# A change to a kernel

A Trainium2 kernel in Tile. Each change is traced through the code before it is run; then its result is given, and at the end why.

## The inputs

From the reference program:

~~~python
kernel_name = 'mk_seq_postln_d1_jaxref_r4_c802eb'
_drawn_inputs = setup_inputs
def setup_inputs(seed: int=0):
    np.random.seed(seed)
    _w = jnp.asarray
    def _L0_attn_setup():
        import jax, jax.numpy as jnp
        import numpy as np
        import math
        D_MODEL = 512
        NUM_HEADS = 16
        HEAD_DIM = D_MODEL // NUM_HEADS
        key = jax.random.key(seed)
        k_x, k_wqkv, k_bqkv, k_wo, k_bo = jax.random.split(key, 5)
        B, S = (2, 512)
        scale = 1.0 / math.sqrt(D_MODEL)
        return {'x': jax.random.normal(k_x, (B, S, D_MODEL), dtype=jnp.float32), 'w_qkv': jax.random.normal(k_wqkv, (3 * D_MODEL, D_MODEL), dtype=jnp.float32) * scale, 'b_qkv': jax.random.normal(k_bqkv, (3 * D_MODEL,), dtype=jnp.float32) * 0.01, 'w_out': jax.random.normal(k_wo, (D_MODEL, D_MODEL), dtype=jnp.float32) * scale, 'b_out': jax.random.normal(k_bo, (D_MODEL,), dtype=jnp.float32) * 0.01}
    _L0_attn_in = _L0_attn_setup()
    def _L0_ffn_setup():
        import jax, jax.numpy as jnp
        import numpy as np
        @jax.custom_vjp
        def ste_sign(x):
            return jnp.sign(x)
        def _ste_fwd(x):
            return (jnp.sign(x), None)
        def _ste_bwd(_, g):
            return (g,)
        ste_sign.defvjp(_ste_fwd, _ste_bwd)
        D_MODEL = 512
        D_HIDDEN = 2048
        key = jax.random.key(seed)
        k_x, k_up, k_dn = jax.random.split(key, 3)
        x = jax.random.normal(k_x, (2, 512, D_MODEL), dtype=jnp.float32)
        up_weight = jax.random.normal(k_up, (D_HIDDEN, D_MODEL), dtype=jnp.float32) * 0.02
        down_weight = jax.random.normal(k_dn, (D_MODEL, D_HIDDEN), dtype=jnp.float32) * 0.02
        up_scale = jnp.ones((D_HIDDEN,), dtype=jnp.float32)
        down_scale = jnp.ones((D_MODEL,), dtype=jnp.float32)
        output_scale = jnp.ones((1,), dtype=jnp.float32)
        return {'x': x, 'up_weight': up_weight, 'down_weight': down_weight, 'up_scale': up_scale, 'down_scale': down_scale, 'output_scale': output_scale}
    _L0_ffn_in = _L0_ffn_setup()
    _d = {'L0_attn_x': _L0_attn_in['x'], 'L0_attn_w_qkv': _L0_attn_in['w_qkv'], 'L0_attn_b_qkv': _L0_attn_in['b_qkv'], 'L0_attn_w_out': _L0_attn_in['w_out'], 'L0_attn_b_out': _L0_attn_in['b_out'], 'L0_ffn_up_weight': _L0_ffn_in['up_weight'], 'L0_ffn_down_weight': _L0_ffn_in['down_weight'], 'L0_ffn_up_scale': _L0_ffn_in['up_scale'], 'L0_ffn_down_scale': _L0_ffn_in['down_scale'], 'L0_ffn_output_scale': _L0_ffn_in['output_scale']}
    _x0 = _d['L0_attn_x']
    _d['L0_attn_x'] = jax.random.normal(jax.random.fold_in(jax.random.key(seed), 1), (2, 1024, 512), dtype=_x0.dtype)
    del _x0
    return _d
def setup_inputs(seed=0):
    import zlib
    import numpy as np
    out = dict(_drawn_inputs(seed))
    spreads = {'L0_ffn_up_scale': (1.0, 0.2), 'L0_ffn_down_scale': (1.0, 0.2)}
    factors = {'L0_attn_b_qkv': 6.112, 'L0_attn_b_out': 6.961}
    for name, (base, spread) in spreads.items():
        noise = np.random.default_rng([zlib.crc32(name.encode()), seed]).standard_normal(out[name].shape)
        drawn = base * np.exp(spread * noise) if base else spread * noise
        out[name] = jnp.asarray(drawn.astype(out[name].dtype))
    for name, factor in factors.items():
        out[name] = (out[name] * factor).astype(out[name].dtype)
    return out
~~~

## The kernel

This version passes the check below.

~~~python
import math
from contextlib import ExitStack
import concourse.bass as bass
import concourse.tile as tile
from concourse import mybir
from concourse.bass import ts
from concourse.masks import make_identity
from concourse._compat import with_exitstack
F32 = mybir.dt.float32
F32R = mybir.dt.float32r
AF = mybir.ActivationFunctionType
ALU = mybir.AluOpType
AX = mybir.AxisListType
PSUM = bass.MemoryType.PSUM
P = 128
EPS = 1e-5
MASKED = -3.0e38
@with_exitstack
def kernel_body(
    ctx: ExitStack,
    tc: tile.TileContext,
    x: bass.AP,
    xT: bass.AP,
    w_qkvT: bass.AP,
    b_qkvP: bass.AP,
    b_v: bass.AP,
    w_outT: bass.AP,
    b_out: bass.AP,
    up_wT: bass.AP,
    down_wT: bass.AP,
    up_scaleP: bass.AP,
    down_scale: bass.AP,
    output_scale: bass.AP,
    out: bass.AP,
    B: int,
    H: int,
):
    nc = tc.nc
    NT, D = x.shape
    F = up_wT.shape[1]
    S = NT // B
    HD = D // H
    NC = D // P
    HPC = P // HD
    NQ = S // P
    NFC = F // P
    TB = 512
    TPB = TB // P
    scale = 1.0 / math.sqrt(HD)
    NU = HPC
    const = ctx.enter_context(tc.tile_pool(name="const", bufs=1))
    ident = const.tile([P, P], F32, tag="ident", name="ident")
    make_identity(nc, ident)
    mask = const.tile([P, P], F32, tag="mask", name="mask")
    nc.gpsimd.memset(mask, 0.0)
    nc.gpsimd.affine_select(
        out=mask,
        in_=mask,
        compare_op=ALU.is_ge,
        fill=MASKED,
        base=0,
        pattern=[[-1, P]],
        channel_multiplier=1,
    )
    epst = const.tile([P, 1], F32, tag="eps", name="epst")
    nc.gpsimd.memset(epst, EPS)
    bqk = const.tile([P, b_qkvP.shape[1]], F32, tag="bqk", name="bqk")
    nc.gpsimd.dma_start(bqk, b_qkvP)
    ups = const.tile([P, NFC], F32, tag="ups", name="ups")
    nc.gpsimd.dma_start(ups, up_scaleP)
    osc = const.tile([P, 1], F32, tag="osc", name="osc")
    nc.gpsimd.dma_start(osc, output_scale.to_broadcast([P, 1]))
    bo = const.tile([P, D], F32, tag="bo", name="bo")
    nc.gpsimd.dma_start(bo, b_out.to_broadcast([P, D]))
    x1 = [const.tile([P, NQ, D], F32, tag=f"x1_{b}", name=f"x1_{b}") for b in range(B)]
    with ExitStack() as c1:
        right = c1.enter_context(ExitStack())
        wp = right.enter_context(tc.tile_pool(name="wqkv", bufs=2, side="right"))
        xp = right.enter_context(tc.tile_pool(name="xT", bufs=1, side="right"))
        hl = right.enter_context(tc.tile_pool(name="halves", bufs=1, side="right"))
        kq = c1.enter_context(tc.tile_pool(name="stacks", bufs=2))
        vp = c1.enter_context(tc.tile_pool(name="v", bufs=2))
        wop = c1.enter_context(tc.tile_pool(name="wout", bufs=1))
        pbuf = c1.enter_context(tc.tile_pool(name="probs", bufs=4))
        ptb = c1.enter_context(tc.tile_pool(name="probsT", bufs=4))
        sm = c1.enter_context(tc.tile_pool(name="small", bufs=6))
        rows = c1.enter_context(tc.tile_pool(name="rows", bufs=1))
        ap = c1.enter_context(tc.tile_pool(name="atT", bufs=1))
        p_sc = c1.enter_context(tc.tile_pool(name="p_sc", bufs=2, space=PSUM))
        p_t = c1.enter_context(tc.tile_pool(name="p_t", bufs=2, space=PSUM))
        p_o = c1.enter_context(tc.tile_pool(name="p_o", bufs=1, space=PSUM))
        p_f = c1.enter_context(tc.tile_pool(name="p_f", bufs=1, space=PSUM))
        load = {"DVE": 0.0, "ACT": 0.0}
        def evict(out, in_, n):
            cost = {"DVE": 60 + n / 0.96, "ACT": 170 + n / 1.2}
            e = min(load, key=lambda k: load[k] + cost[k])
            load[e] += cost[e]
            if e == "DVE":
                nc.vector.tensor_copy(out, in_)
            else:
                nc.scalar.copy(out, in_)
        xts, weights, made = {}, {}, {}
        def load_x(b):
            t = xp.tile([P, NC, S], F32, tag="xT", name=f"xT_{b}")
            for c in range(NC):
                for t0 in range(0, S, TB):
                    nc.sync.dma_start(
                        t[:, c, t0 : t0 + TB], xT[ts(c, P), b * S + t0 : b * S + t0 + TB]
                    )
            xts[b] = t
        def load_w(b, e):
            w = wp.tile([P, NC, 3, P], F32, tag="w", name=f"w_{b}_{e}")
            for n in (1, 0, 2):
                nc.scalar.dma_start(
                    w[:, :, n, :],
                    w_qkvT[:, n * D + e * P : n * D + (e + 1) * P].rearrange(
                        "(c p) f -> p c f", p=P
                    ),
                )
            weights[b, e] = w
        def project(b, e):
            if e == 0:
                load_x(b)
            load_w(b, e)
            xt, w = xts[b], weights.pop((b, e))
            stacks = []
            for n in (1, 0):
                hi = hl.tile([P, S], F32R, tag="hi", name=f"hi_{b}_{e}_{n}")
                lo = hl.tile([P, S], F32R, tag="lo", name=f"lo_{b}_{e}_{n}")
                for t0 in range(0, S, TB):
                    ps = p_f.tile([P, TB], F32, tag="f", name=f"ps_{b}_{e}_{n}_{t0}")
                    for c in range(NC):
                        nc.tensor.matmul(
                            ps,
                            lhsT=w[:, c, n, :],
                            rhs=xt[:, c, t0 : t0 + TB],
                            start=(c == 0),
                            stop=(c == NC - 1),
                        )
                        if c < NC - 1:
                            yield 4
                    full = hl.tile([P, TB], F32, tag="full", name=f"full_{b}_{e}_{n}_{t0}", bufs=2)
                    bias = bqk[:, n * NC + e : n * NC + e + 1]
                    if n == 0:
                        nc.vector.tensor_scalar(full, ps, bias, scale, ALU.add, ALU.mult)
                    else:
                        nc.scalar.activation(full, ps, AF.Identity, bias=bias)
                    h = hi[:, t0 : t0 + TB]
                    nc.gpsimd.tensor_copy(h, full)
                    nc.gpsimd.tensor_tensor(
                        lo[:, t0 : t0 + TB], full, h.bitcast(F32), ALU.subtract
                    )
                    yield 4
                st = kq.tile([P, NU, S], F32R, tag=f"st{n}", name=f"st_{b}_{e}_{n}")
                for g in range(4):
                    half = (hi, lo)[g % 2 if n else g // 2]
                    for u in range(NU):
                        nc.sync.dma_start(
                            st[ts(g, HD), u, :].bitcast(F32), half[ts(u, HD), :].bitcast(F32)
                        )
                stacks.append(st)
            v = vp.tile([P, NQ, P], F32, tag="v", name=f"v_{b}_{e}")
            for t0 in range(0, NQ, 4):
                ps = p_f.tile([P, 4, P], F32, tag="f", name=f"ps_{b}_{e}_v_{t0}")
                for t in range(4):
                    for c in range(NC):
                        nc.tensor.matmul(
                            ps[:, t, :],
                            lhsT=xt[:, c, ts(t0 + t, P)],
                            rhs=w[:, c, 2, :],
                            start=(c == 0),
                            stop=(c == NC - 1),
                        )
                        if (t, c) != (3, NC - 1):
                            yield 1
                evict(v[:, t0 : t0 + 4, :], ps, 4 * P)
                yield 1
            made[b, e] = (stacks[1], stacks[0], v)
        PROJECT = 2 * 2 * NC * 4 + NQ * NC
        wout = wop.tile([P, NC, D], F32, tag="wout", name="wout")
        class Unit:
            def __init__(self, b, e, i, heads):
                self.e, self.i, self.heads = e, i, heads
                self.n = f"{b}_{e}_{i}_{heads[0]}"
                self.N, self.W = (i + 1) * P, 2 * TB // len(heads)
                self.q4, self.k4, self.v = made[b, e]
            def scores(self):
                i, N, W, n, G = self.i, self.N, self.W, self.n, len(self.heads)
                sc = p_sc.tile([P, 2 * TB], F32, tag="sc", name=f"sc_{n}")
                for j, u in enumerate(self.heads):
                    for k0 in range(0, N, TB):
                        k1 = min(k0 + TB, N)
                        nc.tensor.matmul(
                            sc[:, j * W + k0 : j * W + k1],
                            lhsT=self.q4[:, u, ts(i, P)],
                            rhs=self.k4[:, u, k0:k1],
                            start=True,
                            stop=True,
                        )
                        if (j, k1) != (G - 1, N):
                            yield
                sc3 = sc.rearrange("p (g w) -> p g w", g=G)
                nc.vector.tensor_tensor(
                    sc3[:, :, ts(i, P)],
                    sc3[:, :, ts(i, P)],
                    mask[:, None, :].to_broadcast([P, G, P]),
                    ALU.add,
                )
                nm = sm.tile([P, G], F32, tag="nm", name=f"nm_{n}")
                nc.vector.tensor_reduce(nm, sc3[:, :, :N], AX.X, ALU.max, negate=True)
                pr = pbuf.tile([P, 2 * TB], F32, tag="pr", name=f"pr_{n}")
                sums = sm.tile([P, G], F32, tag="sums", name=f"sums_{n}")
                for j in range(G):
                    nc.scalar.activation(
                        pr[:, j * W : j * W + N],
                        sc[:, j * W : j * W + N],
                        AF.Exp,
                        bias=nm[:, j : j + 1],
                        accum_out=sums[:, j : j + 1],
                    )
                nc.vector.reciprocal(sums, sums)
                for j in range(G):
                    nc.gpsimd.tensor_scalar(
                        pr[:, j * W : j * W + N],
                        pr[:, j * W : j * W + N],
                        sums[:, j : j + 1],
                        1.0,
                        ALU.mult,
                        ALU.mult,
                    )
                self.pr = pr
                load["DVE"] += 400 + G * (P + N) / 0.96
                load["ACT"] += G * (390 + N / 1.2)
                yield
            def transposes(self):
                n, W = self.n, self.W
                blocks = [
                    j * W + k * P for j in range(len(self.heads)) for k in range(self.i + 1)
                ]
                pt = self.pt = ptb.tile([P, 8, P], F32, tag="pt", name=f"pt_{n}")
                for g in range(0, len(blocks), 4):
                    some = blocks[g : g + 4]
                    tp = p_t.tile([P, 4, P], F32, tag="tp", name=f"tp_{n}_{g}")
                    for k, at in enumerate(some):
                        nc.tensor.transpose(tp[:, k, :], self.pr[:, at : at + P], ident)
                        if k < len(some) - 1:
                            yield
                    m = len(some)
                    evict(pt[:, g : g + m, :], tp[:, :m, :], m * P)
                    yield
        class Step:
            def __init__(self, b, e, i, groups):
                self.b, self.e, self.i = b, e, i
                self.units = [Unit(b, e, i, g) for g in groups]
                self.cost = 128 * sum(len(g) for g in groups) * (i + 1)
            def values(self):
                b, e, i = self.b, self.e, self.i
                if self.units[0].heads[0] == 0:
                    po[b, e, i] = p_o.tile([P, P], F32, tag="po", name=f"po_{b}_{e}_{i}")
                to, v = po[b, e, i], self.units[0].v
                each = [
                    (u, x.pt, j * (i + 1))
                    for x in self.units
                    for j, u in enumerate(x.heads)
                ]
                for k in range(i + 1):
                    for u, pt, at in each:
                        nc.tensor.matmul(
                            to[ts(u, HD), :],
                            lhsT=v[:, k, ts(u, HD)],
                            rhs=pt[:, at + k, :],
                            start=(k == 0),
                            stop=(k == i),
                        )
                if self.units[-1].heads[-1] == NU - 1:
                    nc.vector.tensor_scalar(
                        atT[b][:, e, ts(i, P)],
                        po.pop((b, e, i)),
                        bqk[:, 2 * NC + e : 2 * NC + e + 1],
                        None,
                        ALU.add,
                    )
                    if e == NC - 1:
                        out_of_heads.append(output(b, i))
        po, atT, out_of_heads, mv = {}, {}, [], {}
        def output(b, i):
            xb = rows.tile([P, D], F32, tag="xb", name=f"xb_{b}_{i}")
            nc.sync.dma_start(xb, x[ts(b * NQ + i, P), :])
            nc.gpsimd.tensor_tensor(xb, xb, bo, ALU.add)
            yield 4
            py = p_f.tile([P, D], F32, tag="f", name=f"py_{b}_{i}")
            for c in range(NC):
                nc.tensor.matmul(
                    py,
                    lhsT=atT[b][:, c, ts(i, P)],
                    rhs=wout[:, c, :],
                    start=(c == 0),
                    stop=(c == NC - 1),
                )
                if c < NC - 1:
                    yield 4
            y = x1[b][:, i, :]
            nc.vector.tensor_tensor(y, py, xb, ALU.add)
            st = sm.tile([P, 6], F32, tag="st", name=f"st_{b}_{i}")
            nc.vector.bn_stats(st, y)
            nc.vector.bn_aggr(mv[b][:, i, :], st)
            if i == NQ - 1:
                m, yb = mv[b], x1[b]
                rs = sm.tile([P, NQ], F32, tag="rs", name=f"rs_{b}")
                nc.scalar.activation(rs, m[:, :, 1], AF.Sqrt, bias=epst)
                nc.vector.reciprocal(rs, rs)
                for t in range(NQ):
                    nc.vector.tensor_scalar(
                        yb[:, t, :],
                        yb[:, t, :],
                        m[:, t, 0:1],
                        rs[:, t : t + 1],
                        ALU.subtract,
                        ALU.mult,
                    )
            yield 4
        chunks = [(b, e) for b in range(B) for e in range(NC)]
        HALVES = {0: [[[0, 1, 2, 3]]], 1: [[[0, 1, 2, 3]]]}
        HALVES |= {i: [[[0, 1]], [[2, 3]]] for i in (2, 3)}
        HALVES |= {i: [[[0], [1]], [[2], [3]]] for i in range(4, NQ)}
        ALL = 128 * NU * NQ * (NQ + 1) / 2
        filler, owed = iter(()), 0.0
        def fill(budget):
            nonlocal owed
            owed += budget
            while owed > 0:
                if out_of_heads:
                    got = next(out_of_heads[0], None)
                    if got is None:
                        out_of_heads.pop(0)
                        continue
                else:
                    got = next(filler, None)
                    if got is None:
                        owed = 0.0
                        return
                owed -= got
        def between(first, second, budget):
            a, z = list(first), list(second)
            n = max(len(a), len(z), 1)
            done = [0, 0]
            for k in range(n):
                for s, gens in enumerate((a, z)):
                    want = (k + 1) * len(gens) // n
                    while done[s] < want:
                        gens[done[s]]()
                        done[s] += 1
                fill(budget / n)
        def products(gen, n):
            return [lambda: next(gen)] * n
        def run(step, before, budget):
            n = max(len(step.units) if step else 0, len(before.units) if before else 0)
            for k in range(n):
                a, z = [], []
                if step and k < len(step.units):
                    u = step.units[k]
                    a = products(u.scores(), len(u.heads) * (1 if u.N <= TB else 2))
                if before and k < len(before.units):
                    u = before.units[k]
                    z = products(u.transposes(), len(u.heads) * (u.i + 1))
                between(a, z, budget / n)
        for got in project(0, 0):
            pass
        nc.sync.dma_start(wout, w_outT.rearrange("(c p) e -> p c e", p=P))
        late = []
        for at, (b, e) in enumerate(chunks):
            if e == 0:
                atT[b] = ap.tile([P, NC, S], F32, tag="atT", name=f"atT_{b}")
                mv[b] = sm.tile([P, NQ, 2], F32, tag=f"mv{b}", name=f"mv_{b}", bufs=1)
            if at + 1 < len(chunks):
                filler = project(*chunks[at + 1])
            if at == 0:
                fill(0.3 * PROJECT)
            steps = [Step(b, e, i, g) for i in range(NQ) for g in HALVES[i]]
            for s in steps:
                run(s, late[-1] if late else None, PROJECT * s.cost / ALL)
                if len(late) == 2:
                    late.pop(0).values()
                late.append(s)
            fill(2 * PROJECT)
            owed = 0.0
        run(None, late[-1], 0)
        for s in late:
            s.values()
        for gen in out_of_heads:
            for got in gen:
                pass
        out_of_heads.clear()
    upp = ctx.enter_context(tc.tile_pool(name="up", bufs=1))
    up = [upp.tile([P, NC, TB], F32R, tag=f"up{g}", name=f"up{g}") for g in range(F // TB)]
    raw = ctx.enter_context(tc.tile_pool(name="raw", bufs=2))
    def load_signs(dst, src):
        w = raw.tile([P, NC, TB], F32, tag="raw", name="raw")
        nc.sync.dma_start(w, src.rearrange("(c p) f -> p c f", p=P))
        nc.scalar.activation(dst, w, AF.Sign)
    for g in range(F // TB):
        load_signs(up[g], up_wT[:, ts(g, TB)])
    dnp = ctx.enter_context(tc.tile_pool(name="down", bufs=1))
    xtp = ctx.enter_context(tc.tile_pool(name="x1T", bufs=2))
    hp = ctx.enter_context(tc.tile_pool(name="hid", bufs=4))
    op = ctx.enter_context(tc.tile_pool(name="outs", bufs=3))
    sm2 = ctx.enter_context(tc.tile_pool(name="small2", bufs=4))
    p_x = ctx.enter_context(tc.tile_pool(name="p_x", bufs=2, space=PSUM))
    p_u = ctx.enter_context(tc.tile_pool(name="p_u", bufs=2, space=PSUM))
    p_d = ctx.enter_context(tc.tile_pool(name="p_d", bufs=1, space=PSUM))
    dsc = dnp.tile([P, D], F32, tag="dsc", name="dsc")
    nc.gpsimd.dma_start(dsc, down_scale.to_broadcast([P, D]))
    NG = NFC // 4
    down = [dnp.tile([P, 4, D], F32R, tag=f"dn{g}", name=f"dn{g}") for g in range(NG)]
    def turn(tb):
        b, t0 = divmod(tb * TPB, NQ)
        hi = xtp.tile([P, NC, TB], F32R, tag="x1H", name=f"x1H_{tb}")
        lo = xtp.tile([P, NC, TB], F32R, tag="x1L", name=f"x1L_{tb}")
        for t in range(TPB):
            tp = p_x.tile([P, NC, P], F32, tag="tp", name=f"tpx_{tb}_{t}")
            for c in range(NC):
                nc.tensor.transpose(tp[:, c, :], x1[b][:, t0 + t, ts(c, P)], ident)
            nc.scalar.copy(hi[:, :, ts(t, P)], tp)
            nc.vector.tensor_tensor(
                lo[:, :, ts(t, P)], tp, hi[:, :, ts(t, P)].bitcast(F32), ALU.subtract
            )
        return hi, lo
    parts = turn(0)
    for g in range(NG):
        load_signs(down[g], down_wT[g * 4 * P : (g + 1) * 4 * P, :])
    BEHIND = 2
    for tb in range(NT // TB):
        b, t0 = divmod(tb * TPB, NQ)
        hi, lo = parts
        pds = [p_d.tile([P, D], F32, tag=f"pd{t}", name=f"pd_{tb}_{t}") for t in range(TPB)]
        hids = {}
        def second(f):
            hh, hl = hids.pop(f)
            for t in range(TPB):
                for n, h in enumerate((hh, hl)):
                    nc.tensor.matmul(
                        pds[t],
                        lhsT=h[:, ts(t, P)],
                        rhs=down[f // 4][:, f % 4, :],
                        start=(f == 0 and n == 0),
                        stop=(f == NFC - 1 and n == 1),
                    )
        for f in range(NFC):
            pu = p_u.tile([P, TB], F32, tag="pu", name=f"pu_{tb}_{f}")
            for c in range(NC):
                for n, xp in enumerate((hi, lo)):
                    nc.tensor.matmul(
                        pu,
                        lhsT=up[f // TPB][:, c, ts(f % TPB, P)],
                        rhs=xp[:, c, :],
                        start=(c == 0 and n == 0),
                        stop=(c == NC - 1 and n == 1),
                    )
            hf = hp.tile([P, TB], F32, tag="hf", name=f"hf_{tb}_{f}")
            nc.scalar.activation(hf, pu, AF.Relu, scale=ups[:, f : f + 1])
            hh = hp.tile([P, TB], F32R, tag="hh", name=f"hh_{tb}_{f}")
            nc.vector.tensor_copy(hh, hf)
            hl = hp.tile([P, TB], F32R, tag="hl", name=f"hl_{tb}_{f}")
            nc.vector.tensor_tensor(hl, hf, hh.bitcast(F32), ALU.subtract)
            hids[f] = hh, hl
            if f >= BEHIND:
                second(f - BEHIND)
        if tb + 1 < NT // TB:
            parts = turn(tb + 1)
        for f in range(NFC - BEHIND, NFC):
            second(f)
        for t in range(TPB):
            y = op.tile([P, D], F32, tag="y", name=f"y_{tb}_{t}")
            nc.vector.scalar_tensor_tensor(y, pds[t], osc, dsc, ALU.mult, ALU.mult)
            nc.gpsimd.tensor_tensor(y, y, x1[b][:, t0 + t, :], ALU.add)
            st = sm2.tile([P, 6], F32, tag="st", name=f"st2_{tb}_{t}")
            nc.vector.bn_stats(st, y)
            m = sm2.tile([P, 2], F32, tag="m", name=f"m2_{tb}_{t}")
            nc.vector.bn_aggr(m, st)
            rs = sm2.tile([P, 1], F32, tag="rs", name=f"rs2_{tb}_{t}")
            nc.scalar.activation(rs, m[:, 1:2], AF.Sqrt, bias=epst)
            nc.vector.reciprocal(rs, rs)
            nc.vector.tensor_scalar(y, y, m[:, 0:1], rs, ALU.subtract, ALU.mult)
            nc.sync.dma_start(out[ts(tb * TPB + t, P), :], y)
def kernel(
    L0_attn_x,
    L0_attn_w_qkv,
    L0_attn_b_qkv,
    L0_attn_w_out,
    L0_attn_b_out,
    L0_ffn_up_weight,
    L0_ffn_down_weight,
    L0_ffn_up_scale,
    L0_ffn_down_scale,
    L0_ffn_output_scale,
):
    import numpy as np
    import concourse.bacc as bacc
    from concourse.bass_utils import run_bass_kernel_spmd
    heads = 16
    x = np.asarray(L0_attn_x)
    B, S, D = x.shape
    x = x.reshape(B * S, D)
    b_qkv, up_scale = np.asarray(L0_attn_b_qkv), np.asarray(L0_ffn_up_scale)
    arrays = {
        "x": x,
        "xT": x.T,
        "w_qkvT": np.asarray(L0_attn_w_qkv).T,
        "b_qkvP": b_qkv.reshape(-1, P).T,
        "b_v": b_qkv[2 * D :].reshape(1, D),
        "w_outT": np.asarray(L0_attn_w_out).T,
        "b_out": np.asarray(L0_attn_b_out).reshape(1, D),
        "up_wT": np.asarray(L0_ffn_up_weight).T,
        "down_wT": np.asarray(L0_ffn_down_weight).T,
        "up_scaleP": up_scale.reshape(-1, P).T,
        "down_scale": np.asarray(L0_ffn_down_scale).reshape(1, D),
        "output_scale": np.asarray(L0_ffn_output_scale).reshape(1, 1),
    }
    arrays = {f"in_{k}": np.ascontiguousarray(a) for k, a in arrays.items()}
    nc = bacc.Bacc("TRN2", target_bir_lowering=False, num_devices=1)
    args = [
        nc.dram_tensor(k, a.shape, mybir.dt.from_np(a.dtype), kind="ExternalInput").ap()
        for k, a in arrays.items()
    ]
    args.append(nc.dram_tensor("out_0", x.shape, F32, kind="ExternalOutput").ap())
    with tile.TileContext(nc) as tc:
        kernel_body(tc, *args, B=B, H=heads)
    r = run_bass_kernel_spmd(nc, [arrays], core_ids=[0])
    return r.results[0]["out_0"].reshape(B, S, D)
~~~

## The check

Each version is built for the chip and then run in the instruction-level simulator with its race detector on. The run must end, and the outputs must be finite and agree with the reference within bounds. A version can fail by a data race, a semaphore race, a deadlock, NaN or inf, wrong values, a read of memory that it has not written, or a refusal by the build. The simulator fills memory that was never written with NaN and refuses most reads of bytes that still belong to an earlier tile. Tile gives a tile its slot at its first write; tiles of one tag take their slots in the order in which the code first writes them, while other ready work may be reordered; a deadlock over slots is found when the kernel is built.

## Change 1, to the kernel above

~~~diff
--- before.py
+++ after.py
@@ -74,6 +74,7 @@
     nc.gpsimd.dma_start(bo, b_out.to_broadcast([P, D]))
     x1 = [const.tile([P, NQ, D], F32, tag=f"x1_{b}", name=f"x1_{b}") for b in range(B)]
     with ExitStack() as c1:
+        c1.enter_context(tc.manual_schedule(engines={mybir.EngineType.PE}))
         right = c1.enter_context(ExitStack())
         wp = right.enter_context(tc.tile_pool(name="wqkv", bufs=2, side="right"))
         xp = right.enter_context(tc.tile_pool(name="xT", bufs=1, side="right"))
~~~

### Trace

1. The single hunk adds `c1.enter_context(tc.manual_schedule(engines={mybir.EngineType.PE}))` as the first entry of `c1`. It covers the whole attention part and ends with `c1`. No tile, shape, index, tag or DRAM address changes. It touches only the order of TensorE instructions, hence every PSUM tag TensorE writes there: `sc` (2 slots), `tp` (2), `po` (1), `f` (1). The builder's code for this context is not printed. Its name and argument are read as keeping TensorE in the written order while other engines stay scheduled.

2. Question: does any tag's written TensorE order place a new tile's first write before the last matmul of the tile holding its slot? For `sc`, `scores()` of one unit finishes its matmuls before the next unit starts, since `run` exhausts its `products`. Readers of older `sc` tiles are DVE and ACT, whose inputs come earlier in TensorE order. No cycle arises there.

3. For `tp`, each tile takes up to four transposes and `evict` follows before the next tile. The `pr` it reads belongs to the preceding step, whose scores were written earlier. This tag closes too.

4. For `po`, one slot: `values()` opens it at head 0, and the step holding head 3 pops it through `nc.vector.tensor_scalar`. Steps of one `i` are adjacent in `late`, so tile i is finished before tile i+1 opens.

5. For `f`, one slot, two generators share it: `project` (`ps`) and `output` (`py`). `project` yields inside its accumulation: `if c < NC - 1: yield 4`. `fill` serves `out_of_heads` first. Question: can `py` be started while `ps` is unfinished?

6. Numbers: NC=4, NQ=8, PROJECT = 64+32 = 96, ALL = 18432. Step budgets are 2.667 (i=0), 5.333 (i=1), 4 each for i=2, then 5.333, 6.667, 8, 9.333 and 10.667 per half step. Chunks 0 to 2 append no output, because `if e == NC - 1` fails; only `project` uses `f`, one tile after another.

7. Chunk at=3, (0,3), filler `project(1,0)`. The first two steps run the values of chunk 2. The third step runs `values()` of i=0 and appends `output(0, 0)`. The budget so far is 2.667+5.333+4 = 12, which is three resumptions of 4: matmuls c=0, 1, 2 of the first `ps`. The c=3 matmul is not written. Next, `output` yields once after the `xb` add, and its second resumption writes the c=0 matmul into `py`. Rounding of the sum 12 could admit a fourth resumption that finishes `ps`, so this trip alone is not certain.

8. Correction for that rounding case: from there outputs take priority. Outputs 0 to 6 need 5 resumptions of 4 each, 140 in all, ending near 152 of the 96+192 = 288 available. The remaining 80 of `project(1,0)` then finish, and `owed = 0.0` follows.

9. Chunk at=4, (1,0), filler `project(1,1)`, starting from `owed` 0. Step i=0 runs `values()` of (0,3,7) for heads 0 and 1; step i=1 runs heads 2 and 3 and appends `output(0, 7)`. The budget spent is 8: two resumptions, or three with rounding. The first `ps` therefore has two or three of its four matmuls written. Step i=2 then gives 4 and its second half 4 more, and later fills more, all to `output(0, 7)` first, so the `py` matmul c=0 is written before `ps` c=3. At least one crossing thus exists whatever the rounding.

10. Consequence: `py` needs the only `f` slot. The slot is released only after `full` is computed from `ps`, which needs the c=3 matmul. In written order that matmul stands behind `py` on TensorE. `py` waits for `ps`, and `ps` waits for TensorE to pass `py`. Without the added line the scheduler may issue the rest of `ps` while `py` waits for its slot; that freedom is what the context removes.

11. Other kinds of fault: Tile still generates all semaphores, and no access is added, so no race, unwritten read or wrong operand follows. The bank count is unchanged: `sc` 4, `tp` 2, `po` 1, `f` 1, 8 banks.

12. Weighing: the `f` crossing is certain and is met as slots are assigned, before any simulation. The expected result is a slot deadlock reported when the kernel is built, first at `py_0_0`, or at `py_0_7` in the rounding case. The remaining doubt is the unprinted behaviour of the context.

Verdict before the run: it deadlocks (chance of passing: 6 in 100).

### Result

The version deadlocked.

~~~text
DeadlockException: Deadlock detected!
Tile xb_0_1_2875 (needed by I-2876, InstDMACopy from kernel.py::289) is waiting for a slot of tag 'xb' of pool 'rows' (bufs=1); all of that tag's slots are held by xb_0_0_2733.
Tile w_1_2_4281 (needed by I-4282, InstDMACopy from kernel.py::115) is waiting for a slot of tag 'w' of pool 'wqkv' (bufs=2); all of that tag's slots are held by w_1_0_2586, w_1_1_3465.
Tile py_0_0_2770 (needed by I-2771, InstMatmult from kernel.py::294) is waiting for a slot of tag 'f' of pool 'p_f' (bufs=1); all of that tag's slots are held by ps_1_0_1_0_2592.
If the tiles on a line above must be live at the same time, raise bufs= for their tag or give some of them another tag.
  line 527, in kernel: with tile.TileContext(nc) as tc:
~~~

## Trying a fix

Steps 7 and 10 found it: `py_0_0` waits for the one `f` slot, held by unfinished `ps_1_0_1_0`; `xb_0_1` and `w_1_2` wait behind them. `py` gets its own tag and bank. The same order would next block `atT_1`, so pending outputs are drained first.

~~~diff
--- before.py
+++ after.py
@@ -89,5 +89,5 @@
         ap = c1.enter_context(tc.tile_pool(name="atT", bufs=1))
         p_sc = c1.enter_context(tc.tile_pool(name="p_sc", bufs=2, space=PSUM))
-        p_t = c1.enter_context(tc.tile_pool(name="p_t", bufs=2, space=PSUM))
+        p_t = c1.enter_context(tc.tile_pool(name="p_t", bufs=1, space=PSUM))
         p_o = c1.enter_context(tc.tile_pool(name="p_o", bufs=1, space=PSUM))
         p_f = c1.enter_context(tc.tile_pool(name="p_f", bufs=1, space=PSUM))
@@ -257,4 +257,8 @@
             def values(self):
                 b, e, i = self.b, self.e, self.i
+                if e == 0 and i == 0:
+                    while out_of_heads:
+                        for got in out_of_heads.pop(0):
+                            pass
                 if self.units[0].heads[0] == 0:
                     po[b, e, i] = p_o.tile([P, P], F32, tag="po", name=f"po_{b}_{e}_{i}")
@@ -290,5 +294,5 @@
             nc.gpsimd.tensor_tensor(xb, xb, bo, ALU.add)
             yield 4
-            py = p_f.tile([P, D], F32, tag="f", name=f"py_{b}_{i}")
+            py = p_f.tile([P, D], F32, tag="y", name=f"py_{b}_{i}")
             for c in range(NC):
                 nc.tensor.matmul(
~~~

An open `ps` no longer blocks `py`. Banks stay at 8: `sc` 4, `tp` 1, `po` 1, `f` 1, `y` 1; each `tp` is evicted before the next opens. The drain writes the matmuls of `output(0, 7)` before `po_1_0_1`, which otherwise waits through `po_1_0_0` for the single `atT` slot. SBUF is unchanged. The risk is an unseen cycle or the unprinted scheduling context, which weighs less than the recounted order. Chance of passing: 86 in 100.

The patched version passed the check.

The pass confirms that the three hunks together remove the reported deadlock; the patched version was not run on a chip. The patch cures the fault and keeps the added line. It gives up the second `tp` slot, hence the overlap of one `tp` eviction with the next tile's transposes, and the spreading of the rest of `output(0, 7)` over later steps. No run tested the new tag without the drain, so the drain's need rests on the recount of `atT`.

## Why change 1 failed

Under the added context TensorE keeps the written order, so a tile's first matmul must not be written before the last matmul of the tile whose slot it needs. This comes from the message, the code and the stated slot behaviour. The kernel before the change was safe because TensorE work could be reordered. For the failing version the build stops with no program.

By recount, an eviction that needs a slot is bound likewise: the matmuls still reading the old `atT` tile must be written before any matmul that waits for that eviction.

The trace in hindsight. The forecast was right, by the true cause. Steps 6 and 7 decided it: their numbers recount, and the message settles the rounding doubt of steps 7 and 8 and the meaning of the context that step 1 assumed.

Step 4 is false where it takes the `po` tile as finished before the next one opens. For (1, 0, 0) the `po` eviction writes `atT_1`, and pool `atT` has `bufs=1`. `output(0, 7)` still reads `atT_0`; of its matmuls only c = 0 is written when `po_1_0_1` opens, with c = 1 to 3 following. By this recount that is a second slot cycle, which the trace missed and no run showed alone. The patched version drains `out_of_heads` at the start of `values()` for e = 0 and i = 0, so it lacks that cycle.

To carry over. When a change pins TensorE to the written order, check each tag, above all a single-slot one shared by interleaved generators, for a TensorE instruction that waits for a new tile's slot and is written before a TensorE instruction that the release of that slot waits for. Follow evictions too, since their destination tile may itself wait for a slot.
